# A change to a kernel

A Trainium2 kernel in raw Bass. Each change is traced through the code before it is run; then its result is given, and at the end why.

## The inputs

From the reference program:

~~~python
kernel_name = 'mk_gnn_preln_d2_gnn_r8_5d7da8'
~~~

The reference program's inputs, by name, type and shape:

~~~text
x: float32 [6250, 512]
src: int32 [100000]
dst: int32 [100000]
edge_attr_4: float32 [100000, 4]
edge_attr_8: float32 [100000, 8]
L0_gnn_W0: float32 [512, 512]
L0_gnn_b0: float32 [512]
L0_gnn_lw0: float32 [512, 512]
L0_gnn_lb0: float32 [512]
L0_gnn_g0: float32 [512]
L0_gnn_be0: float32 [512]
L0_gnn_W1: float32 [512, 512]
L0_gnn_b1: float32 [512]
L0_gnn_lw1: float32 [512, 512]
L0_gnn_lb1: float32 [512]
L0_gnn_g1: float32 [512]
L0_gnn_be1: float32 [512]
L0_gnn_pw: float32 [512, 512]
L0_gnn_pb: float32 [512]
L1_gnn_W_up0: float32 [128, 128]
L1_gnn_W_up1: float32 [128, 128]
L1_gnn_W_mlp1: float32 [8, 64]
L1_gnn_W_mlp2: float32 [64, 64]
L1_gnn_W_mlp3: float32 [64, 64]
L1_gnn_W_mlp4: float32 [64, 512]
L1_gnn_W_out0: float32 [256, 128]
L1_gnn_W_out1: float32 [256, 128]
~~~

## The kernel

This version passes the check below. Parts that the changes do not touch are left out, as marked.

~~~python
from contextlib import ExitStack
import concourse.bass as bass
from concourse import mybir
P = 128
N, D, E = 6250, 512, 100000
NW = (N + P - 1) // P
NPAD = NW * P
TAIL = N - (NW - 1) * P
NT = 784
NG = NT // 2
NB = 8
NF = 4
NU = 4
KC = D // P
HID = 64
RB = 8
EPS = 1e-5
SILU_2MOM = 1.679177
AVG = 10.0
ALU = mybir.AluOpType
ACT = mybir.ActivationFunctionType
F32 = mybir.dt.float32
BF16 = mybir.dt.bfloat16
F16 = mybir.dt.float16
I32 = mybir.dt.int32
X = mybir.AxisListType.X
def build(nc, a, out):
    with ExitStack() as ctx:
        def sb(name, shape, dt=F32):
            return ctx.enter_context(nc.sbuf_tensor(name, shape, dt))
        def sem(name):
            return ctx.enter_context(nc.semaphore(name))
        def dram(name, shape, dt=F32):
            return nc.dram_tensor(name, shape, dt).ap()
        hid_d = dram("hid_d", (NG, P, P))
        tab_d = [dram("tab0_d", (NPAD, 2 * D), F16), dram("tab1_d", (NPAD, 2 * D), F16)]
        r0_d = dram("r0_d", (NPAD, D))
        x1_d = dram("x1_d", (NPAD, D))
        up_d = dram("up_d", (NPAD, D))
        ext_d = dram("ext_d", (2, NG))
        rng_d = dram("rng_d", (NW, 2), I32)
        bank = [ctx.enter_context(nc.psum_tensor(f"bank{i}", [P, D], F32)) for i in range(8)]
        src_i = sb("src_i", [P, NT], I32)
        dst_f = sb("dst_f", [P, NT])
        y_t = sb("y_t", [P, NT * 4])
        ident = sb("ident", [P, P])
        iota = sb("iota", [P, P])
        iota_w = sb("iota_w", [P, P])
        zeros = sb("zeros", [P, D], BF16)
        eps = sb("eps", [P, 1])
        rdeg = sb("rdeg", [P, NW])
        dinv = sb("dinv", [P, NW])
        dinv2 = sb("dinv2", [P, NW])
        rng = sb("rng", [1, 2 * NW], I32)
        dup = sb("dup", [P, 2, NW])
        dse = sb("dse", [P, 2, NW])
        rse = sb("rse", [P, 2, NW])
        bound = sb("bound", [P, 2, 8])
        dense_w = sb("dense_w", [P, 5, KC, D])
        W = {k: dense_w[:, i, :, :] for i, k in enumerate(("W0", "lw0", "W1", "lw1", "pw"))}
# ... lines 61 to 68 left out
        ring_h = ring[:, :].bitcast(F16).rearrange("p (b k n) -> p b k n", b=NB, k=2)
        ring_u = ring[:, 0:NU * 2 * D].rearrange("p (b k n) -> p b k n", b=NU, k=2)
        early = [ring[:, i * NT:(i + 1) * NT] for i in range(5)]
        dst_i, hi_i, lo_i = (t.bitcast(I32) for t in early[0:3])
        hi_f, lo_f = early[3:5]
        dst_g = ring[0:NG // 4, 5 * NT:5 * NT + 1024].bitcast(I32)
# ... lines 75 to 95 left out
        tn = sb("tn", [P, 2, D])
        t32 = sb("t32", [P, 2, D])
        tout = sb("tout", [P, 2, 2 * D], F16)
# ... lines 99 to 104 left out
        idx = sb("idx", [P, NB, 2], I32)
# ... lines 106 to 109 left out
        AT = sb("AT", [P, 8, P])
# ... lines 111 to 127 left out
        def s(name):
            return sem(name)
# ... lines 130 to 132 left out
        s_cst, s_wz, s_wsc, s_rcol = s("constants_ready"), s("weights_zeroed"), s("weights_scaled"), s("ranges_ready")
# ... lines 134 to 139 left out
        x_in = [s(f"x_in{i}") for i in range(2)]
# ... lines 141 to 144 left out
        n_g, n_t32, n_hi = s("norm_times_g"), s("norm_table_f32"), s("norm_table_high")
        def peeled(eng, stages):
            depth = max(d for d, _ in stages)
            for w in range(depth + 1):
                for d, f in stages:
                    if w - d >= 0:
                        f(w - d)
            with eng.Fori(depth + 1, NW) as w:
                for d, f in stages:
                    f(w - d)
            for w in range(NW, NW + depth):
                for d, f in stages:
                    if w - d < NW:
                        f(w - d)
        def after(eng, sm, w, per=1):
            if isinstance(w, int):
                if w > 0:
                    eng.wait_ge(sm, w * per)
            else:
                eng.wait_ge(sm, w * per)
        def looped(eng, body, n):
            body(0)
            with eng.Fori(1, n) as i:
                body(i)
        def rows(t, w):
            return t[w * P:(w + 1) * P, :] if isinstance(w, int) else t[bass.ds(w * P, P), :]
        def col(t, w):
            return t[:, w:w + 1] if isinstance(w, int) else t[:, bass.ds(w, 1)]
        def window_range(eng, w):
            at = w * 2
            if isinstance(w, int):
                la, ha = rng[0:1, at:at + 1], rng[0:1, at + 1:at + 2]
            else:
                la, ha = rng[0:1, bass.ds(at, 1)], rng[0:1, bass.ds(w * 2 + 1, 1)]
            return eng.value_load(la, min_val=0, max_val=NG - 2), eng.value_load(ha, min_val=2, max_val=NG)
        def pick(eng, sel, lo, hi, body):
            if hi - lo == 1:
                body(lo)
                return
            mid = (lo + hi) // 2
            with eng.If(sel < mid):
                pick(eng, sel, lo, mid, body)
            with eng.Else():
                pick(eng, sel, mid, hi, body)
        def over_windows(eng, window):
            window(0)
            window(1)
            with eng.Fori(2, NW - 1) as w:
                window(w)
            window(NW - 1)
        block = ctx.enter_context(nc.Block())
        def gcn_sems(L):
            names = ("used", "onehot", "arrived", "sum_done", "agg_ready", "self_in", "self_high", "self_done",
                     "turned", "at_a", "at_b", "dense_done", "y_read", "relu_done", "r_stored", "tab_stored",
                     "stats", "std", "scale", "tn", "t32", "high", "tout", "r0_in", "xs_ready", "xs_turned", "xT_ready",
                     "proj_done", "x_in", "x1_ready", "x1_stored", "h_ready", "h_turned", "hT_ready", "up_done",
                     "up_ready", "up_stored")
            S = {k: s(f"gcn{L}_{k}") for k in names}
            S["got"] = [s(f"gcn{L}_gathered{k}") for k in range(NF)]
            return S
        G = [gcn_sems(0), gcn_sems(1)]
        w_bank = [[bank[2], bank[3]], [bank[7], bank[5]]]
        m_bank = [bank[4], bank[6]]
        M = {k: s("tp_" + k) for k in (
            "idx_ready", "w_done", "w13", "t2", "q0", "p2", "u_used", "w_read", "onehot", "seg_done",
            "sum_done", "mA", "mB", "turned", "mT_a", "mT_b", "o_done", "x1_in", "out_ready", "stored")}
        M["got"] = [s(f"tp_gathered{k}") for k in range(NU)]
        M["hid_in"] = [s(f"tp_hidden_in{k}") for k in range(2)]
        @block.sync
        def _(sp):
            for t, k in ((src_i[:, :], "src_t"), (dst_i, "dst_t"), (dst_g, "dst_g"), (y_t[:, :], "ea_t")):
                sp.dma_start(t, a[k]).then_inc(s_edge, 16)
            for k in bia:
                sp.dma_start(bia[k][:, :], a[k].rearrange("(a d) -> a d", a=1).broadcast_to([P, D])).then_inc(s_small, 16)
            sp.dma_start(wup[:, 0, :], a["W_up0"]).then_inc(s_small, 16)
            sp.dma_start(wup[:, 1, :], a["W_up1"]).then_inc(s_small, 16)
            sp.dma_start(wo[:, 0:2, :], a["W_out0"].rearrange("(c p) n -> p c n", p=P)).then_inc(s_small, 16)
            sp.dma_start(wo[:, 2:4, :], a["W_out1"].rearrange("(c p) n -> p c n", p=P)).then_inc(s_small, 16)
            sp.wait_ge(s_wz, 3)
            for t, k, n in ((w1, "W_mlp1", RB), (w2, "W_mlp2", HID), (w3, "W_mlp3", HID)):
                for h in range(2):
                    sp.dma_start(t[h * n:(h + 1) * n, h * HID:(h + 1) * HID], a[k]).then_inc(s_small, 16)
            for h in range(2):
                for c, f in enumerate((0, 2, 1, 3)):
                    sp.dma_start(w4[h * HID:(h + 1) * HID, c * P:(c + 1) * P],
                                 a["W_mlp4"][:, f * P:(f + 1) * P]).then_inc(s_small, 16)
# ... lines 231 to 240 left out
            def load_x(j):
                for b in range(2):
                    if not isinstance(j, int) or j > 0:
                        sp.wait_ge(n_h, j * 2 - 1 + b)
                    sp.dma_start(xin[:, b, :], a["x"][bass.ds((j * 2 + b) * P, P), :]).then_inc(x_in[b], 16)
            def store_table(j):
                for b in range(2):
                    sp.wait_ge(n_out, j * 2 + 1 + b)
                    sp.dma_start(tab_d[0][bass.ds((j * 2 + b) * P, P), :], tout[:, b, :]).then_inc(t_st[b], 16)
            load_x(0)
            with sp.Fori(0, NW // 2 - 1) as j:
                load_x(j + 1)
                store_table(j)
            sp.wait_ge(n_h, NW - 2)
            sp.dma_start(xin[0:TAIL, 0, :], a["x"][N - TAIL:N, :]).then_inc(x_in[0], 16)
            store_table(NW // 2 - 1)
            sp.wait_ge(n_out, NW)
            sp.dma_start(tab_d[0][(NW - 1) * P:, :], tout[:, 0, :]).then_inc(t_st[0], 16)
            sp.wait_ge(t_st[0], 16 * (NW // 2 + 1))
            sp.wait_ge(t_st[1], 16 * (NW // 2))
            for L in range(2):
                S = G[L]
                def self_rows(w, S=S, L=L):
                    after(sp, S["self_done"], w)
                    sp.dma_start(tw[:, :], rows(tab_d[L], w)).then_inc(S["self_in"], 16)
                def store_r(w, S=S):
                    sp.wait_ge(S["relu_done"], w + 1)
                    sp.dma_start(rows(r0_d, w), r[:, :]).then_inc(S["r_stored"], 16)
                def store_tab(w, S=S):
                    sp.wait_ge(S["tout"], w + 1)
                    sp.dma_start(rows(tab_d[1], w), tout[:, 0, :]).then_inc(S["tab_stored"], 16)
                def load_r0(w, S=S):
                    after(sp, S["xs_ready"], w)
                    sp.dma_start(r0w[:, :], rows(r0_d, w)).then_inc(S["r0_in"], 16)
                def load_x(w, S=S):
                    after(sp, S["x1_ready"], w)
                    if isinstance(w, int) and w == NW - 1:
                        sp.dma_start(xw[0:TAIL, :], a["x"][N - TAIL:N, :]).then_inc(S["x_in"], 16)
                    else:
                        sp.dma_start(xw[:, :], rows(a["x"], w)).then_inc(S["x_in"], 16)
                def store_x1(w, S=S):
                    sp.wait_ge(S["x1_ready"], w + 1)
                    sp.dma_start(rows(x1_d, w), x1[:, :]).then_inc(S["x1_stored"], 16)
                def store_up(w, S=S):
                    sp.wait_ge(S["up_ready"], w + 1)
                    sp.dma_start(rows(up_d, w), uo[:, :]).then_inc(S["up_stored"], 16)
                c = sp.alloc_register(f"sp_gcn{L}_count")
                sp.reg_mov(c, 1)
                def relay(w, S=S, c=c):
                    lo, hi = window_range(sp, w)
                    with sp.Fori(lo, hi) as g:
                        n = sp.snap(c)
                        def arrived(b):
                            sp.wait_ge(S["got"][b], sp.snap((n + (NF - 1)) // NF * 32))
                            sp.nop().then_inc(S["arrived"], 1)
                            sp.reg_add(c, c, 1)
                        pick(sp, sp.snap(n % NF), 0, NF, arrived)
                def load_ef(j):
                    for b in range(2):
                        if not isinstance(j, int) or j > 0:
                            sp.wait_ge(m1, j * 2 - 1 + b)
                        sp.dma_start(ef[:, b, :], a["ef_t"][:, bass.ds((j * 2 + b) * D, D)]).then_inc(ef_in[b], 16)
                def store_hid(j):
                    for b in range(2):
                        sp.wait_ge(a3, j * 2 + 1 + b)
                        sp.dma_start(hid_d[bass.ds((j * 2 + b) * 4, 4), :, :].rearrange("g p e -> p g e"),
                                     hC[:, b, :].rearrange("p (g e) -> p g e", g=4)).then_inc(hid_out[b], 16)
                if L == 0:
                    peeled(sp, [(0, relay), (0, load_ef), (0, self_rows), (4, store_hid), (3, store_r), (3, store_tab)])
                    sp.wait_ge(S["r_stored"], 16 * NW)
                    sp.wait_ge(S["tab_stored"], 16 * NW)
                else:
                    peeled(sp, [(0, relay), (0, self_rows), (2, load_r0), (5, store_x1), (4, load_x), (7, store_up)])
                    sp.wait_ge(S["x1_stored"], 16 * NW)
                    sp.wait_ge(S["up_stored"], 16 * NW)
            sp.wait_ge(hid_out[0], 16 * (NG // 8))
            sp.wait_ge(hid_out[1], 16 * (NG // 8))
            c = sp.alloc_register("sp_tp_count")
            sp.reg_mov(c, 1)
            def hidden(w):
                lo, hi = window_range(sp, w)
                with sp.Fori(lo, hi) as g:
                    n = sp.snap(c)
                    def load(b):
                        sp.wait_ge(M["w_done"], n)
                        sp.reg_add(c, c, 1)
                        sp.dma_start(hid[:, b, :], hid_d[bass.ds(g, 1), :, :].rearrange("g p e -> p (g e)")).then_inc(
                            M["hid_in"][b], 16)
                    pick(sp, sp.snap(n % 2), 0, 2, load)
            def load_x1(w):
                after(sp, M["out_ready"], w)
                sp.dma_start(xw[:, :], rows(x1_d, w)).then_inc(M["x1_in"], 16)
            def store_out(w):
                sp.wait_ge(M["out_ready"], w + 1)
                if isinstance(w, int) and w == NW - 1:
                    sp.dma_start(out[N - TAIL:N, :], x1[0:TAIL, :]).then_inc(M["stored"], 16)
                else:
                    sp.dma_start(rows(out, w), x1[:, :]).then_inc(M["stored"], 16)
            peeled(sp, [(0, hidden), (2, store_out), (1, load_x1)])
            sp.wait_ge(M["stored"], 16 * NW)
        @block.gpsimd
        def _(g_):
            g_.iota(iota_i[:, :], [[1, P]], base=0, channel_multiplier=0).then_inc(s_cst, 1)
            g_.iota(pid_i[:, :], [[1, 1]], base=0, channel_multiplier=1).then_inc(s_cst, 1)
            g_.iota(asc_i[:, :], [[1, NG]], base=1, channel_multiplier=0).then_inc(s_cst, 1)
            g_.iota(wlo_i[:, :], [[1, 1]], base=0, channel_multiplier=P).then_inc(s_cst, 1)
            g_.memset(eps[:, :], EPS).then_inc(s_cst, 1)
            g_.memset(zeros[:, :], 0.0).then_inc(s_cst, 1)
            g_.memset(w1[:, :], 0.0).then_inc(s_wz, 1)
            g_.memset(w2[:, :], 0.0).then_inc(s_wz, 1)
            g_.memset(w3[:, :], 0.0).then_inc(s_wz, 1)
            def norm_tiles(j, bs):
                for b in bs:
                    g_.wait_ge(n_t, j * 2 + 1 + b)
                    g_.tensor_tensor(tn[:, b, :], tn[:, b, :], bia["g0"][:, :], ALU.mult).then_inc(n_g, 1)
                for b in bs:
                    g_.wait_ge(n_hi, j * 2 + 1 + b)
                    g_.tensor_tensor(tout[:, b, D:], t32[:, b, :], tout[:, b, 0:D], ALU.subtract).then_inc(n_out, 1)
            looped(g_, lambda j: norm_tiles(j, (0, 1)), NW // 2)
            norm_tiles(NW // 2, (0,))
            def gathers(S, table, name, buffers, ring_v, idx_t, idx_by_pool):
                c = g_.alloc_register(f"pool_{name}_count")
                g_.reg_mov(c, 1)
                d = g_.alloc_register(f"pool_{name}_issued")
                g_.reg_mov(d, 0)
                def body(w):
                    lo, hi = window_range(g_, w)
                    with g_.Fori(lo, hi) as g:
                        n = g_.snap(c)
                        if idx_by_pool:
                            g_.wait_ge(S["u_used"], n)
                        else:
                            g_.wait_ge(S["onehot"], n)
                            g_.reg_add(c, c, 1)
                            g_.wait_ge(S["arrived"], n)
                            g_.reg_add(d, d, 1)
                        def gather(b):
                            if idx_by_pool:
                                g_.tensor_copy(idx_t[:, b, :], src_i[:, bass.ds(g * 2, 2)]).then_inc(S["idx_ready"], 1)
                                g_.wait_ge(S["idx_ready"], c)
                                g_.reg_add(c, c, 1)
                            for k in range(2):
                                g_.indirect_dma_start(ring_v[:, b, k, :], None, table,
                                                      bass.IndirectOffsetOnAxis(idx_t[:, b, k:k + 1], 0)).then_inc(S["got"][b % len(S["got"])], 16)
                        pick(g_, g_.snap(n % buffers), 0, buffers, gather)
                peeled(g_, [(0, body)])
            g_.wait_ge(s_edge, 64)
            g_.wait_ge(s_rld, 16)
            g_.wait_ge(t_st[0], 16 * (NW // 2 + 1))
            g_.wait_ge(t_st[1], 16 * (NW // 2))
            gathers(G[0], tab_d[0], "gcn0", NB, ring_h, idx, False)
            g_.wait_ge(G[0]["tab_stored"], 16 * NW)
            gathers(G[1], tab_d[1], "gcn1", NB, ring_h, idx, False)
            g_.wait_ge(G[1]["up_stored"], 16 * NW)
            gathers(M, up_d, "tp", NU, ring_u, idx, True)
        @block.scalar
        def _(ac):
            ac.wait_ge(s_small, 16 * (len(bia) + 4 + 6 + 8))
            ac.mul(w1[:, :], w1[:, :], RB ** -0.5)
            for t in (w2, w3):
                ac.mul(t[:, :], t[:, :], SILU_2MOM * HID ** -0.5)
            ac.mul(w4[:, 0:3 * P], w4[:, 0:3 * P], SILU_2MOM * HID ** -0.5)
            ac.mul(w4[:, 3 * P:], w4[:, 3 * P:], SILU_2MOM * HID ** -0.5 * 3 ** -0.5)
            ac.mul(wup[:, :, :], wup[:, :, :], P ** -0.5)
            ac.mul(wo[:, :, :], wo[:, :, :], (2 * P) ** -0.5 / AVG)
            ac.drain()
            ac.nop().then_inc(s_wsc, 1)
            ac.wait_ge(deg_ready, 1)
            ac.activation(rdeg[:, :], rdeg[:, :], ACT.Sqrt).then_inc(deg_sq, 1)
            def norm_tiles(base, j, bs):
                for b in bs:
                    ac.wait_ge(n_st1, base + 1 + b)
                    ac.activation(mv[:, b, 2:3], mv[:, b, 1:2], ACT.Sqrt, bias=eps[:, 0:1]).then_inc(n_sd1, 1)
                for b in bs:
                    ac.wait_ge(n_rs1, base + 1 + b)
                    ac.activation(hrel[:, b, :], xin[:, b, :], ACT.Relu, bias=mv[:, b, 4:5],
                                  scale=mv[:, b, 3:4]).then_inc(n_h, 1)
                for b in bs:
                    ac.wait_ge(n_st2, base + 1 + b)
                    ac.activation(mv[:, b, 2:3], mv[:, b, 1:2], ACT.Sqrt, bias=eps[:, 0:1]).then_inc(n_sd2, 1)
                for b in bs:
                    ac.wait_ge(n_rs2, base + 1 + b)
                    ac.activation(tn[:, b, :], hrel[:, b, :], ACT.Identity, bias=mv[:, b, 4:5],
                                  scale=mv[:, b, 3:4]).then_inc(n_t, 1)
                for b in bs:
                    ac.wait_ge(n_t32, base + 1 + b)
                    after(ac, t_st[b], j, 16)
                    ac.copy(tout[:, b, 0:D], t32[:, b, :]).then_inc(n_hi, 1)
            looped(ac, lambda j: norm_tiles(j * 2, j, (0, 1)), NW // 2)
            norm_tiles(NW - 1, NW // 2, (0,))
            ac.wait_ge(s_rld, 16)
            for L in range(2):
                S = G[L]
                def self_high(w, S=S, L=L):
                    ac.wait_ge(S["self_in"], (w + 1) * 16)
                    after(ac, S["self_done"], w)
                    ac.mul(hw0[:, :], tw[:, 0:D], col(rse[:, L, :], w)).then_inc(S["self_high"], 1)
                def aggregate(w, S=S, L=L):
                    ac.wait_ge(S["sum_done"], w + 1)
                    after(ac, S["turned"], w)
                    ac.mul(agg[:, :], bank[0][:, :], col(dse[:, L, :], w)).then_inc(S["agg_ready"], 1)
                def copy_at(w, S=S):
                    ac.wait_ge(S["turned"], w + 1)
                    after(ac, S["dense_done"], w)
                    ac.copy(AT[:, 0:4, :], bank[1][:, :].rearrange("p (c n) -> p c n", c=4)).then_inc(S["at_a"], 1)
                def relu_r(w, S=S, L=L):
                    ac.wait_ge(S["y_read"], w + 1)
                    if L == 0:
                        after(ac, S["r_stored"], w, 16)
                    else:
                        after(ac, S["xs_ready"], w)
                    ac.activation(r[:, :], yb[:, :], ACT.Relu).then_inc(S["relu_done"], 1)
                def std(w, S=S):
                    ac.wait_ge(S["stats"], w + 1)
                    ac.activation(mv[:, 0, 2:3], mv[:, 0, 1:2], ACT.Sqrt, bias=eps[:, 0:1]).then_inc(S["std"], 1)
                def scaled(w, S=S):
                    ac.wait_ge(S["scale"], w + 1)
                    ac.activation(tn[:, 0, :], r[:, :], ACT.Identity, bias=mv[:, 0, 4:5],
                                  scale=mv[:, 0, 3:4]).then_inc(S["tn"], 1)
                def high(w, S=S):
                    ac.wait_ge(S["t32"], w + 1)
                    after(ac, S["tab_stored"], w, 16)
                    ac.copy(tout[:, 0, 0:D], t32[:, 0, :]).then_inc(S["high"], 1)
                def copy_xT(w, S=S):
                    ac.wait_ge(S["xs_turned"], w + 1)
                    after(ac, S["proj_done"], w)
                    ac.copy(xT[:, :, :], bank[4][:, :].rearrange("p (c n) -> p c n", c=4)).then_inc(S["xT_ready"], 1)
                def relu_h(w, S=S):
                    ac.wait_ge(S["scale"], w + 1)
                    after(ac, S["h_turned"], w)
                    ac.activation(hrel[:, 0, :], x1[:, :], ACT.Relu, bias=mv[:, 0, 4:5],
                                  scale=mv[:, 0, 3:4]).then_inc(S["h_ready"], 1)
                def copy_hT(w, S=S):
                    ac.wait_ge(S["h_turned"], w + 1)
                    after(ac, S["up_done"], w)
                    ac.copy(hT[:, :, :], bank[6][:, :].rearrange("p (c n) -> p c n", c=4)).then_inc(S["hT_ready"], 1)
                def up_out(w, S=S):
                    ac.wait_ge(S["up_done"], w + 1)
                    after(ac, S["up_stored"], w, 16)
                    ac.copy(uo[:, :], bank[7][:, :]).then_inc(S["up_ready"], 1)
                def act1(j):
                    for b in range(2):
                        ac.wait_ge(m1, j * 2 + 1 + b)
                        if not isinstance(j, int) or j > 0:
                            ac.wait_ge(m2, j * 2 - 1 + b)
                        ac.activation(hA[:, b, :], bank[4 + b][:, :], ACT.Silu).then_inc(a1, 1)
                def act2(j):
                    for b in range(2):
                        ac.wait_ge(m2, j * 2 + 1 + b)
                        if not isinstance(j, int) or j > 0:
                            ac.wait_ge(m3, j * 2 - 1 + b)
                        ac.activation(hB[:, b, :], bank[6 + b][:, :], ACT.Silu).then_inc(a2, 1)
                def act3(j):
                    for b in range(2):
                        after(ac, hid_out[b], j, 16)
                        ac.wait_ge(m3, j * 2 + 1 + b)
                        ac.activation(hC[:, b, :], bank[4 + b][:, :], ACT.Silu).then_inc(a3, 1)
# ... lines 498 to 510 left out
            def weigh(g):
                n = ac.snap(c)
                def pair(u):
# ... lines 514 to 516 left out
                    ac.drain()
                    ac.wait_ge(M["got"][u], ac.snap((n + (NU - 1)) // NU * 32))
                    for k in range(2):
                        ins = ac.mul(q0[:, b, k, :], ring_u[:, u, k, P:2 * P], yg[:, b, 4 * k + 1:4 * k + 2])
                    ins.then_inc(M["q0"], 1)
                    ac.wait_ge(M["w_done"], n + 2)
                    ac.wait_ge(M["u_used"], n + (NU - 1))
                    for k in range(2):
                        ins = ac.mul(w13[:, k, :], w_bank[k][0][:, 0:2 * P], yg[:, b, 4 * k:4 * k + 1])
# ... lines 526 to 535 left out
            def first_pair(w):
                lo, hi = window_range(ac, w)
                ac.reg_mov(lo_r, lo)
                ac.reg_mov(hi_r, hi)
                weigh(lo)
            def rest(w):
                with ac.Fori(ac.snap(lo_r) + 1, ac.snap(hi_r)) as g:
                    weigh(g)
            def keep_a(w):
                ac.wait_ge(M["sum_done"], w + 1)
                after(ac, M["turned"], w)
                ac.copy(mA[:, :], bank[0][:, :]).then_inc(M["mA"], 1)
            def copy_mT(w):
                ac.wait_ge(M["turned"], w + 1)
                after(ac, M["o_done"], w)
                ac.copy(mT[:, 0:4, :], bank[4][:, :].rearrange("p (c n) -> p c n", c=4)).then_inc(M["mT_a"], 1)
            def window(w):
                rest(w)
                if not isinstance(w, int) or w < NW - 1:
                    first_pair(w + 1)
                keep_a(w)
                copy_mT(w)
            first_pair(0)
            over_windows(ac, window)
        @block.vector
        def _(ve):
            ve.wait_ge(s_edge, 64)
            ve.tensor_scalar(hi_i[:, :], dst_i[:, :], 7, None, ALU.arith_shift_right)
            ve.tensor_scalar(lo_i[:, :], dst_i[:, :], 127, None, ALU.bitwise_and)
            ve.tensor_copy(dst_f[:, :], dst_i[:, :])
            for h in range(2):
                dg = dst_g[:, :].rearrange("p (q e) -> p q e", q=4)
                ve.tensor_reduce(ext[:, h, :], dg, X, ALU.min if h == 0 else ALU.max)
            ve.drain()
            ve.nop().then_inc(s_gext, 1)
            ve.tensor_copy(hi_f[:, :], hi_i[:, :])
            ve.tensor_copy(lo_f[:, :], lo_i[:, :])
            ve.wait_ge(s_cst, 6)
            ve.tensor_copy(iota[:, :], iota_i[:, :])
            ve.tensor_copy(pid[:, :], pid_i[:, :])
            ve.tensor_copy(asc[:, :], asc_i[:, :])
            ve.tensor_copy(wlo[:, :], wlo_i[:, :])
            ve.drain()
            ve.tensor_scalar(ident[:, :], iota[:, :], pid[:, 0:1], None, ALU.is_equal)
            ve.wait_ge(s_small, 16 * (len(bia) + 4 + 6 + 8))
            ve.tensor_tensor(bia["b0"][:, :], bia["b0"][:, :], bia["lb0"][:, :], ALU.add)
            ve.tensor_tensor(bia["b1"][:, :], bia["b1"][:, :], bia["lb1"][:, :], ALU.add)
            ve.wait_ge(s_extld, 16)
            ve.tensor_scalar(rcol[:, 4:5], wlo[:, :], float(P), None, ALU.add)
            ve.tensor_scalar(rtmp[:, :], asc[:, :], -1.0, float(NG + 1), ALU.mult, ALU.add)
            ve.drain()
            ve.scalar_tensor_tensor(out=rtmp2[:, :], in0=extb[:, 1, :], scalar=wlo[:, 0:1], in1=rtmp[:, :],
                                    op0=ALU.is_ge, op1=ALU.mult)
# ... lines 589 to 628 left out
            ve.wait_ge(deg_sum, 1)
            ve.tensor_scalar(rdeg[:, :], bank[6][:, 0:NW], 1.0, None, ALU.add).then_inc(deg_ready, 1)
            ve.wait_ge(deg_sq, 1)
            ve.reciprocal(dinv[:, :], rdeg[:, :])
# ... lines 633 to 638 left out
            ve.drain()
            ve.nop().then_inc(deg_ready, 1)
            def stats(src, b):
                ve.bn_stats(st[:, b, :], src)
                ve.drain()
                return ve.bn_aggr(mv[:, b, 0:2], st[:, b, :])
            def scale(b, dcol=None):
                ve.reciprocal(mv[:, b, 3:4], mv[:, b, 2:3])
                ve.drain()
                if dcol is not None:
                    ve.tensor_tensor(mv[:, b, 3:4], mv[:, b, 3:4], dcol, ALU.mult)
                    ve.drain()
                return ve.scalar_tensor_tensor(out=mv[:, b, 4:5], in0=mv[:, b, 0:1], scalar=-1.0, in1=mv[:, b, 3:4],
                                               op0=ALU.mult, op1=ALU.mult)
            def affine(b, dst, g, be, dcol):
                ve.tensor_tensor(tn[:, b, :], tn[:, b, :], g[:, :], ALU.mult)
                ve.drain()
                return ve.scalar_tensor_tensor(out=dst, in0=be[:, :], scalar=dcol, in1=tn[:, b, :],
                                               op0=ALU.mult, op1=ALU.add)
            def norm_tiles(base, j, bs):
                for b in bs:
                    ve.wait_ge(x_in[b], (j + 1) * 16)
                    stats(xin[:, b, :], b).then_inc(n_st1, 1)
                for b in bs:
                    ve.wait_ge(n_sd1, base + 1 + b)
                    scale(b).then_inc(n_rs1, 1)
                for b in bs:
                    ve.wait_ge(n_h, base + 1 + b)
                    stats(hrel[:, b, :], b).then_inc(n_st2, 1)
                for b in bs:
                    ve.wait_ge(n_sd2, base + 1 + b)
                    scale(b, col(dup[:, 0, :], base + b)).then_inc(n_rs2, 1)
                for b in bs:
                    ve.wait_ge(n_g, base + 1 + b)
                    if not isinstance(j, int) or j > 0:
                        ve.wait_ge(n_out, base - 1 + b)
                    ve.scalar_tensor_tensor(out=t32[:, b, :], in0=bia["be0"][:, :], scalar=col(dup[:, 0, :], base + b),
                                            in1=tn[:, b, :], op0=ALU.mult, op1=ALU.add).then_inc(n_t32, 1)
            looped(ve, lambda j: norm_tiles(j * 2, j, (0, 1)), NW // 2)
            norm_tiles(NW - 1, NW // 2, (0,))
            ve.wait_ge(s_rld, 16)
            for L in range(2):
                S = G[L]
                c = ve.alloc_register(f"dve_gcn{L}_count")
                ve.reg_mov(c, 1)
                ve.tensor_copy(iota_w[:, :], iota[:, :])
                def onehots(w, S=S, c=c):
                    lo, hi = window_range(ve, w)
                    ve.drain()
                    with ve.Fori(lo, hi) as g:
                        n = ve.snap(c)
                        ve.wait_ge(S["used"], n)
                        ve.tensor_copy(idx[:, bass.ds(n % NB, 1), :].rearrange("p b k -> p (b k)"),
                                       src_i[:, bass.ds(g * 2, 2)])
                        ve.tensor_tensor(ohp[:, bass.ds(n % NB, 1), :, :].rearrange("p b k e -> p (b k) e"),
                                         iota_w[:, :].unsqueeze(1).broadcast_to([P, 2, P]),
                                         dst_f[:, bass.ds(g * 2, 2)].unsqueeze(2).broadcast_to([P, 2, P]),
                                         ALU.is_equal).then_inc(S["onehot"], 1)
                        ve.reg_add(c, c, 1)
                    ve.drain()
                    ve.tensor_scalar(iota_w[:, :], iota_w[:, :], float(P), None, ALU.add)
                def self_rows(w, S=S, L=L):
                    ve.wait_ge(S["self_high"], w + 1)
                    after(ve, S["turned"], w)
                    ve.scalar_tensor_tensor(out=hw[:, :], in0=tw[:, D:], scalar=col(rse[:, L, :], w), in1=hw0[:, :],
                                            op0=ALU.mult, op1=ALU.add)
                    ve.drain()
                    ve.wait_ge(S["agg_ready"], w + 1)
                    ve.scalar_tensor_tensor(out=agg[:, :], in0=hw[:, :], scalar=col(dinv2, w), in1=agg[:, :],
                                            op0=ALU.mult, op1=ALU.add).then_inc(S["self_done"], 1)
                def copy_at(w, S=S):
                    ve.wait_ge(S["turned"], w + 1)
                    after(ve, S["dense_done"], w)
                    ve.tensor_copy(AT[:, 4:8, :], bank[2][:, :].rearrange("p (c n) -> p c n", c=4)).then_inc(S["at_b"], 1)
                def add_bias(w, S=S, L=L):
                    ve.wait_ge(S["dense_done"], w + 1)
                    after(ve, S["relu_done"], w)
                    ve.tensor_tensor(yb[:, :], bank[3][:, :], bia["b0" if L == 0 else "b1"][:, :],
                                     ALU.add).then_inc(S["y_read"], 1)
                def second_norm(w, S=S):
                    ve.wait_ge(S["relu_done"], w + 1)
                    stats(r[:, :], 0).then_inc(S["stats"], 1)
                    ve.wait_ge(S["std"], w + 1)
                    scale(0, col(dup[:, 1, :], w)).then_inc(S["scale"], 1)
                    ve.wait_ge(S["tn"], w + 1)
                    affine(0, t32[:, 0, :], bia["g1"], bia["be1"], col(dup[:, 1, :], w)).then_inc(S["t32"], 1)
                    ve.wait_ge(S["high"], w + 1)
                    ve.tensor_tensor(tout[:, 0, D:], t32[:, 0, :], tout[:, 0, 0:D], ALU.subtract).then_inc(S["tout"], 1)
                def project_in(w, S=S):
                    ve.wait_ge(S["relu_done"], w + 1)
                    ve.wait_ge(S["r0_in"], (w + 1) * 16)
                    after(ve, S["xs_turned"], w)
                    ve.tensor_tensor(xs[:, :], r[:, :], r0w[:, :], ALU.add).then_inc(S["xs_ready"], 1)
                def residual(w, S=S):
                    ve.wait_ge(S["x_in"], (w + 1) * 16)
                    ve.wait_ge(S["proj_done"], w + 1)
                    after(ve, S["x1_stored"], w, 16)
                    after(ve, S["h_ready"], w)
                    ve.tensor_tensor(x1[:, :], bank[5][:, :], bia["pb"][:, :], ALU.add)
                    ve.drain()
                    ve.tensor_tensor(x1[:, :], x1[:, :], xw[:, :], ALU.add).then_inc(S["x1_ready"], 1)
                    ve.drain()
                    stats(x1[:, :], 0).then_inc(S["stats"], 1)
                    ve.wait_ge(S["std"], w + 1)
                    scale(0).then_inc(S["scale"], 1)
                if L == 0:
                    peeled(ve, [(0, onehots), (2, copy_at), (1, self_rows), (3, add_bias), (3, second_norm)])
# ... lines 746 to 790 left out
            def first_pair(w):
                lo, hi = window_range(ve, w)
                ve.reg_mov(lo_r, lo)
                ve.reg_mov(hi_r, hi)
                messages(lo)
            def rest(w):
                with ve.Fori(ve.snap(lo_r) + 1, ve.snap(hi_r)) as g:
                    messages(g)
                ve.drain()
                ve.tensor_scalar(iota_w[:, :], iota_w[:, :], float(P), None, ALU.add)
                ve.drain()
            def keep_b(w):
                ve.wait_ge(M["sum_done"], w + 1)
                after(ve, M["turned"], w)
                ve.tensor_copy(mB[:, :], bank[1][:, :]).then_inc(M["mB"], 1)
            def copy_mT(w):
                ve.wait_ge(M["turned"], w + 1)
                after(ve, M["o_done"], w)
                ve.tensor_copy(mT[:, 4:8, :], m_bank[1][:, :].rearrange("p (c n) -> p c n", c=4)).then_inc(M["mT_b"], 1)
            def finish(w):
                ve.wait_ge(M["x1_in"], (w + 1) * 16)
                ve.wait_ge(M["o_done"], w + 1)
                after(ve, M["stored"], w, 16)
                ve.tensor_tensor(x1[:, 0:P], xw[:, 0:P], bank[6][:, 0:P], ALU.add)
                ve.tensor_tensor(x1[:, P:].rearrange("p (v m) -> p v m", m=3), xw[:, P:].rearrange("p (v m) -> p v m", m=3),
                                 bank[6][:, P:].rearrange("p (m v) -> p v m", m=3), ALU.add).then_inc(M["out_ready"], 1)
            def window(w):
                rest(w)
                if not isinstance(w, int) or w > 0:
                    finish(w - 1)
                if not isinstance(w, int) or w < NW - 1:
                    first_pair(w + 1)
                keep_b(w)
                copy_mT(w)
# ... lines 825 to 829 left out
        def _(pe):
            pe.wait_ge(s_wsc, 1)
            def touch(t, n, start):
                return pe.matmul(t, zeros[:, 0:P], zeros[:, 0:n], start=start, stop=not start, skip_group_check=True)
            def degrees(j, b):
                pe.wait_ge(oh_rdy, j * 2 + 1 + b)
                for t in range(8):
                    ins = pe.matmul(bank[6][:, 0:NW], ohl[:, b, t, :], ohh[:, b, t, :], start=False, stop=False,
                                    skip_group_check=True)
                ins.then_inc(oh_used, 1)
            def histogram(j):
                degrees(j, 0)
                degrees(j, 1)
            touch(bank[6][:, 0:NW], NW, True)
            looped(pe, histogram, NT // 16)
            touch(bank[6][:, 0:NW], NW, False).then_inc(deg_sum, 1)
            pe.wait_ge(s_big, 16 * len(W))
            pe.wait_ge(deg_ready, 1)
            pe.wait_ge(s_rld, 16)
            for L in range(2):
                S = G[L]
                WC, WL = (W["W0"], W["lw0"]) if L == 0 else (W["W1"], W["lw1"])
                c = pe.alloc_register(f"pe_gcn{L}_count")
                pe.reg_mov(c, 1)
                pe.nop().then_inc(S["used"], NB)
                pe.nop().then_inc(S["arrived"], NF)
                def edge_sum(w, S=S, c=c):
                    lo, hi = window_range(pe, w)
                    after(pe, S["agg_ready"], w)
                    touch(bank[0][:, :], D, True)
                    with pe.Fori(lo, hi) as g:
                        n = pe.snap(c)
                        pe.wait_ge(S["arrived"], n + NF)
                        at = pe.snap(n % NB * 2)
                        for k in range(2):
                            for h in range(2):
                                ins = pe.matmul(bank[0][:, :], ohp_k[:, bass.ds(at + k, 1), :].rearrange("p b n -> p (b n)"),
                                                ring_k[:, bass.ds((at + k) * 2 + h, 1), :].rearrange("p b n -> p (b n)"),
                                                start=False, stop=False, skip_group_check=True)
                        ins.then_inc(S["used"], 1)
                        pe.reg_add(c, c, 1)
                    touch(bank[0][:, :], D, False).then_inc(S["sum_done"], 1)
                def turn(w, S=S):
                    pe.wait_ge(S["self_done"], w + 1)
                    after(pe, S["at_a"], w)
                    after(pe, S["at_b"], w)
                    for i in range(8):
                        sr = (agg if i < 4 else hw)[:, (i % 4) * P:(i % 4 + 1) * P]
                        ins = pe.transpose(bank[1 + i // 4][:, (i % 4) * P:(i % 4 + 1) * P], sr, ident[:, :])
                    ins.then_inc(S["turned"], 1)
                def dense(w, S=S, WC=WC, WL=WL):
                    pe.wait_ge(S["at_a"], w + 1)
                    pe.wait_ge(S["at_b"], w + 1)
                    after(pe, S["y_read"], w)
                    for i in range(8):
                        ins = pe.matmul(bank[3][:, :], AT[:, i, :], (WC if i < 4 else WL)[:, i % 4, :],
                                        start=(i == 0), stop=(i == 7))
                    ins.then_inc(S["dense_done"], 1)
                def turn_xs(w, S=S):
                    pe.wait_ge(S["xs_ready"], w + 1)
                    after(pe, S["xT_ready"], w)
                    for i in range(4):
                        ins = pe.transpose(bank[4][:, i * P:(i + 1) * P], xs[:, i * P:(i + 1) * P], ident[:, :])
                    ins.then_inc(S["xs_turned"], 1)
                def project(w, S=S):
                    pe.wait_ge(S["xT_ready"], w + 1)
                    after(pe, S["x1_ready"], w)
                    for i in range(4):
                        ins = pe.matmul(bank[5][:, :], xT[:, i, :], W["pw"][:, i, :], start=(i == 0), stop=(i == 3))
                    ins.then_inc(S["proj_done"], 1)
                def turn_h(w, S=S):
                    pe.wait_ge(S["h_ready"], w + 1)
                    after(pe, S["hT_ready"], w)
                    for i in range(4):
                        sr = hrel[:, 0, 0:P] if i == 0 else hrel[:, 0, P:].rearrange("p (u m) -> p m u", m=3)[:, i - 1, :]
                        ins = pe.transpose(bank[6][:, i * P:(i + 1) * P], sr, ident[:, :])
                    ins.then_inc(S["h_turned"], 1)
                def up(w, S=S):
                    pe.wait_ge(S["hT_ready"], w + 1)
                    after(pe, S["up_ready"], w)
                    for i in range(4):
                        ins = pe.matmul(bank[7][:, i * P:(i + 1) * P], hT[:, i, :], wup[:, min(i, 1), :], start=True, stop=True)
                    ins.then_inc(S["up_done"], 1)
                def layer1(j):
                    for b in range(2):
# ... lines 915 to 920 left out
                def layer2(j):
                    for b in range(2):
                        pe.wait_ge(a1, j * 2 + 1 + b)
                        if not isinstance(j, int) or j > 0:
                            pe.wait_ge(a2, j * 2 - 1 + b)
                        pe.matmul(bank[6 + b][:, :], w2[:, :], hA[:, b, :], start=True, stop=True).then_inc(m2, 1)
# ... lines 927 to 986 left out
            def weights_ahead():
                n = pe.snap(c)
                def step(b):
                    edge_weights(n, b)
                    sum_pair(n - 1, 1 - b)
                pick(pe, pe.snap(n % 2), 0, 2, step)
                pe.reg_add(c, c, 1)
            def window(w):
                lo, hi = window_range(pe, w)
                after(pe, M["mA"], w)
                after(pe, M["mB"], w)
                touch(bank[0][:, :], D, True)
                touch(bank[1][:, :], D, True)
                if not isinstance(w, int) or w > 0:
                    turn_m(w - 1)
                with pe.Fori(lo + 1, hi) as g:
                    weights_ahead()
                if not isinstance(w, int) or w > 0:
                    out_product(w - 1)
                if not isinstance(w, int) or w < NW - 1:
                    weights_ahead()
                else:
                    n = pe.snap(c)
                    pick(pe, pe.snap(n % 2), 0, 2, lambda b: sum_pair(n - 1, 1 - b))
                touch(bank[0][:, :], D, False)
                touch(bank[1][:, :], D, False).then_inc(M["sum_done"], 1)
# ... lines 1013 to 1017 left out
_SHORT = {"W0": "L0_gnn_W0", "b0": "L0_gnn_b0", "lb0": "L0_gnn_lb0", "g0": "L0_gnn_g0", "be0": "L0_gnn_be0",
# ... lines 1019 to 1022 left out
def kernel(**inputs):
# ... lines 1024 to 1041 left out
    for name, v in laid.items():
        v = _np.ascontiguousarray(v)
        arrays[f"in_{name}_dram"] = v
        args[name] = nc.dram_tensor(f"in_{name}_dram", v.shape, _mybir.dt.from_np(v.dtype), kind="ExternalInput").ap()
    out = nc.dram_tensor("out_0_dram", (N, D), _mybir.dt.float32, kind="ExternalOutput").ap()
# ... lines 1047 to 1050 left out
~~~

## The check

Each version is built for the chip and then run in the instruction-level simulator with its race detector on. The run must end, and the outputs must be finite and agree with the reference within bounds. A version can fail by a data race, a semaphore race, a deadlock, NaN or inf, wrong values, a read of memory that it has not written, or a refusal by the build. The simulator fills memory that was never written with NaN and refuses most reads of bytes that still belong to an earlier tile.

## Change 1, to the kernel above

~~~diff
--- before.py
+++ after.py
@@ -9,7 +9,6 @@
 NT = 784
 NG = NT // 2
 NB = 8
-NF = 4
 NU = 4
 KC = D // P
 HID = 64
@@ -40,7 +39,7 @@
         ext_d = dram("ext_d", (2, NG))
         rng_d = dram("rng_d", (NW, 2), I32)
         bank = [ctx.enter_context(nc.psum_tensor(f"bank{i}", [P, D], F32)) for i in range(8)]
-        src_i = sb("src_i", [P, NT], I32)
+        src_i = sb("src_i", [P, NT + 2], I32)
         dst_f = sb("dst_f", [P, NT])
         y_t = sb("y_t", [P, NT * 4])
         ident = sb("ident", [P, P])
@@ -194,13 +193,15 @@
             window(NW - 1)
         block = ctx.enter_context(nc.Block())
         def gcn_sems(L):
-            names = ("used", "onehot", "arrived", "sum_done", "agg_ready", "self_in", "self_high", "self_done",
-                     "turned", "at_a", "at_b", "dense_done", "y_read", "relu_done", "r_stored", "tab_stored",
-                     "stats", "std", "scale", "tn", "t32", "high", "tout", "r0_in", "xs_ready", "xs_turned", "xT_ready",
-                     "proj_done", "x_in", "x1_ready", "x1_stored", "h_ready", "h_turned", "hT_ready", "up_done",
-                     "up_ready", "up_stored")
+            names = ("used", "idx_ready", "onehot", "arrived", "sum_done", "agg_ready", "self_in", "self_high",
+                     "self_done", "turned", "at_a", "at_b", "dense_done", "y_read", "relu_done", "stats", "std", "scale")
+            if L == 0:
+                names += ("r_stored", "tab_stored", "tn", "t32", "high", "tout")
+            else:
+                names += ("r0_in", "xs_ready", "xs_turned", "xT_ready", "proj_done", "x_in", "x1_ready", "x1_stored",
+                          "h_ready", "h_turned", "hT_ready", "up_done", "up_ready", "up_stored")
             S = {k: s(f"gcn{L}_{k}") for k in names}
-            S["got"] = [s(f"gcn{L}_gathered{k}") for k in range(NF)]
+            S["got"] = [s(f"gcn{L}_gathered{k}") for k in range(NB)]
             return S
         G = [gcn_sems(0), gcn_sems(1)]
         w_bank = [[bank[2], bank[3]], [bank[7], bank[5]]]
@@ -212,7 +213,7 @@
         M["hid_in"] = [s(f"tp_hidden_in{k}") for k in range(2)]
         @block.sync
         def _(sp):
-            for t, k in ((src_i[:, :], "src_t"), (dst_i, "dst_t"), (dst_g, "dst_g"), (y_t[:, :], "ea_t")):
+            for t, k in ((src_i[:, 0:NT], "src_t"), (dst_i, "dst_t"), (dst_g, "dst_g"), (y_t[:, :], "ea_t")):
                 sp.dma_start(t, a[k]).then_inc(s_edge, 16)
             for k in bia:
                 sp.dma_start(bia[k][:, :], a[k].rearrange("(a d) -> a d", a=1).broadcast_to([P, D])).then_inc(s_small, 16)
@@ -291,10 +292,10 @@
                     with sp.Fori(lo, hi) as g:
                         n = sp.snap(c)
                         def arrived(b):
-                            sp.wait_ge(S["got"][b], sp.snap((n + (NF - 1)) // NF * 32))
+                            sp.wait_ge(S["got"][b], sp.snap((n + (NB - 1)) // NB * 32))
                             sp.nop().then_inc(S["arrived"], 1)
                             sp.reg_add(c, c, 1)
-                        pick(sp, sp.snap(n % NF), 0, NF, arrived)
+                        pick(sp, sp.snap(n % NB), 0, NB, arrived)
                 def load_ef(j):
                     for b in range(2):
                         if not isinstance(j, int) or j > 0:
@@ -346,6 +347,7 @@
             g_.iota(wlo_i[:, :], [[1, 1]], base=0, channel_multiplier=P).then_inc(s_cst, 1)
             g_.memset(eps[:, :], EPS).then_inc(s_cst, 1)
             g_.memset(zeros[:, :], 0.0).then_inc(s_cst, 1)
+            g_.memset(src_i[:, NT:], 0).then_inc(s_cst, 1)
             g_.memset(w1[:, :], 0.0).then_inc(s_wz, 1)
             g_.memset(w2[:, :], 0.0).then_inc(s_wz, 1)
             g_.memset(w3[:, :], 0.0).then_inc(s_wz, 1)
@@ -358,41 +360,63 @@
                     g_.tensor_tensor(tout[:, b, D:], t32[:, b, :], tout[:, b, 0:D], ALU.subtract).then_inc(n_out, 1)
             looped(g_, lambda j: norm_tiles(j, (0, 1)), NW // 2)
             norm_tiles(NW // 2, (0,))
-            def gathers(S, table, name, buffers, ring_v, idx_t, idx_by_pool):
+            def gathers(S, table, name, buffers, ring_v, idx_t):
                 c = g_.alloc_register(f"pool_{name}_count")
                 g_.reg_mov(c, 1)
-                d = g_.alloc_register(f"pool_{name}_issued")
-                g_.reg_mov(d, 0)
                 def body(w):
                     lo, hi = window_range(g_, w)
                     with g_.Fori(lo, hi) as g:
                         n = g_.snap(c)
-                        if idx_by_pool:
-                            g_.wait_ge(S["u_used"], n)
-                        else:
-                            g_.wait_ge(S["onehot"], n)
+                        g_.wait_ge(S["u_used"], n)
+                        def gather(b):
+                            g_.tensor_copy(idx_t[:, b, :], src_i[:, bass.ds(g * 2, 2)]).then_inc(S["idx_ready"], 1)
+                            g_.wait_ge(S["idx_ready"], c)
                             g_.reg_add(c, c, 1)
-                            g_.wait_ge(S["arrived"], n)
-                            g_.reg_add(d, d, 1)
-                        def gather(b):
-                            if idx_by_pool:
-                                g_.tensor_copy(idx_t[:, b, :], src_i[:, bass.ds(g * 2, 2)]).then_inc(S["idx_ready"], 1)
-                                g_.wait_ge(S["idx_ready"], c)
-                                g_.reg_add(c, c, 1)
                             for k in range(2):
                                 g_.indirect_dma_start(ring_v[:, b, k, :], None, table,
-                                                      bass.IndirectOffsetOnAxis(idx_t[:, b, k:k + 1], 0)).then_inc(S["got"][b % len(S["got"])], 16)
+                                                      bass.IndirectOffsetOnAxis(idx_t[:, b, k:k + 1], 0)).then_inc(S["got"][b], 16)
                         pick(g_, g_.snap(n % buffers), 0, buffers, gather)
+                peeled(g_, [(0, body)])
+            def gathers_ahead(S, table, name):
+                c = g_.alloc_register(f"pool_{name}_count")
+                g_.reg_mov(c, 1)
+                d = g_.alloc_register(f"pool_{name}_copied")
+                g_.reg_mov(d, 0)
+                def body(w):
+                    lo, hi = window_range(g_, w)
+                    n = g_.snap(c)
+                    slot, first = g_.snap(n % NB), g_.snap(lo * 2)
+                    if not isinstance(w, int) or w > 0:
+                        g_.wait_ge(S["idx_ready"], g_.snap(d))
+                    g_.reg_add(d, d, 1)
+                    g_.wait_ge(S["used"], n)
+                    g_.tensor_copy(idx[:, bass.ds(slot, 1), :].rearrange("p b k -> p (b k)"),
+                                   src_i[:, bass.ds(first, 2)]).then_inc(S["idx_ready"], 1)
+                    with g_.Fori(lo, hi) as g:
+                        n = g_.snap(c)
+                        copied, following, ahead = g_.snap(d), g_.snap(n + 1), g_.snap(g * 2 + 2)
+                        def gather(b):
+                            def row(k):
+                                g_.indirect_dma_start(ring_h[:, b, k, :], None, table,
+                                                      bass.IndirectOffsetOnAxis(idx[:, b, k:k + 1], 0)).then_inc(S["got"][b], 16)
+                            g_.wait_ge(S["idx_ready"], copied)
+                            g_.reg_add(d, d, 1)
+                            row(0)
+                            g_.wait_ge(S["used"], following)
+                            g_.reg_add(c, c, 1)
+                            g_.tensor_copy(idx[:, (b + 1) % NB, :], src_i[:, bass.ds(ahead, 2)]).then_inc(S["idx_ready"], 1)
+                            row(1)
+                        pick(g_, g_.snap(n % NB), 0, NB, gather)
                 peeled(g_, [(0, body)])
             g_.wait_ge(s_edge, 64)
             g_.wait_ge(s_rld, 16)
             g_.wait_ge(t_st[0], 16 * (NW // 2 + 1))
             g_.wait_ge(t_st[1], 16 * (NW // 2))
-            gathers(G[0], tab_d[0], "gcn0", NB, ring_h, idx, False)
+            gathers_ahead(G[0], tab_d[0], "gcn0")
             g_.wait_ge(G[0]["tab_stored"], 16 * NW)
-            gathers(G[1], tab_d[1], "gcn1", NB, ring_h, idx, False)
+            gathers_ahead(G[1], tab_d[1], "gcn1")
             g_.wait_ge(G[1]["up_stored"], 16 * NW)
-            gathers(M, up_d, "tp", NU, ring_u, idx, True)
+            gathers(M, up_d, "tp", NU, ring_u, idx)
         @block.scalar
         def _(ac):
             ac.wait_ge(s_small, 16 * (len(bia) + 4 + 6 + 8))
@@ -570,7 +594,7 @@
             ve.nop().then_inc(s_gext, 1)
             ve.tensor_copy(hi_f[:, :], hi_i[:, :])
             ve.tensor_copy(lo_f[:, :], lo_i[:, :])
-            ve.wait_ge(s_cst, 6)
+            ve.wait_ge(s_cst, 7)
             ve.tensor_copy(iota[:, :], iota_i[:, :])
             ve.tensor_copy(pid[:, :], pid_i[:, :])
             ve.tensor_copy(asc[:, :], asc_i[:, :])
@@ -688,8 +712,6 @@
                     with ve.Fori(lo, hi) as g:
                         n = ve.snap(c)
                         ve.wait_ge(S["used"], n)
-                        ve.tensor_copy(idx[:, bass.ds(n % NB, 1), :].rearrange("p b k -> p (b k)"),
-                                       src_i[:, bass.ds(g * 2, 2)])
                         ve.tensor_tensor(ohp[:, bass.ds(n % NB, 1), :, :].rearrange("p b k e -> p (b k) e"),
                                          iota_w[:, :].unsqueeze(1).broadcast_to([P, 2, P]),
                                          dst_f[:, bass.ds(g * 2, 2)].unsqueeze(2).broadcast_to([P, 2, P]),
@@ -852,14 +874,14 @@
                 c = pe.alloc_register(f"pe_gcn{L}_count")
                 pe.reg_mov(c, 1)
                 pe.nop().then_inc(S["used"], NB)
-                pe.nop().then_inc(S["arrived"], NF)
                 def edge_sum(w, S=S, c=c):
                     lo, hi = window_range(pe, w)
                     after(pe, S["agg_ready"], w)
                     touch(bank[0][:, :], D, True)
                     with pe.Fori(lo, hi) as g:
                         n = pe.snap(c)
-                        pe.wait_ge(S["arrived"], n + NF)
+                        pe.wait_ge(S["arrived"], n)
+                        pe.wait_ge(S["onehot"], n)
                         at = pe.snap(n % NB * 2)
                         for k in range(2):
                             for h in range(2):
~~~

### Trace

1. The diff, hunk by hunk.
   - `NF = 4` is deleted.
   - `src_i` grows from `NT` to `NT + 2` int32 columns.
   - `gcn_sems` splits its names by layer, adds `idx_ready`, and gives `got` `NB` entries.
   - The load of `src_i` targets `src_i[:, 0:NT]`.
   - `relay` on SP counts modulo `NB` instead of `NF`.
   - Pool gains `memset(src_i[:, NT:], 0)` with a seventh `s_cst` increment.
   - `gathers` keeps only its M form. New `gathers_ahead` writes `idx` on Pool, one group ahead, for both GCN layers.
   - DVE waits `s_cst` 7 and loses its `idx` copy in `onehots`.
   - PE drops the `arrived` preload, and waits `arrived` n and `onehot` n.

2. Names and semaphore count. Before, each layer had 37 names and 4 `got`, 82 in all. Now 18 are common: layer 0 has 18+6+8 = 32 and layer 1 has 18+14+8 = 40, 72 in all. The Trainium skill gives 256 hardware semaphores per core; the total falls. Is a dropped key still looked up? Most lookups sit inside stage bodies and run only when the stage is called. `relu_r` takes `r_stored` only for `L == 0` and `xs_ready` otherwise. SP's L=0 list uses `r_stored`, `tab_stored`, `tout`, all present; its L=1 list uses `r0_in`, `xs_ready`, `x1_stored`, `x_in`, `up_stored`, all present. DVE's `second_norm` is listed for L=0. Some L=1 lists are left out. In the printed lists every key exists.

3. `src_i` columns. Group g reads columns 2g and 2g+1; the prefetch reads `ahead = g * 2 + 2`. With hi at most `NG` = 392, the last g is 391, so the prefetch reads 784..785, inside 786. `first = lo * 2` is at most 780. The DMA writes 0..783 and the memset 784..785, so nothing is unwritten. Is the memset ordered before Pool's later copy? DVE waits `s_cst` 7, then goes on to the norms, whose semaphores lead through ScalarE's `n_t` to Pool's `n_t` wait, and the gathers follow it in Pool's stream. Closed by `ve.wait_ge(s_cst, 7)`. The DMA side closes at `g_.wait_ge(s_edge, 64)`. `src_i` itself grows by 8 bytes per partition.

4. `got` and `relay`. Group n uses b = n%8; both rows post 16 to `got[b]`. Trip n=1: b=1, threshold (1+7)//8*32 = 32. n=8: b=0, 15//8 = 1, 32. n=9: b=1, 64. n=17: 96. These match 32 per use. Can group 9's increments mix with group 1's wait? Row 0 of group 9 comes after `used` >= 9, meaning PE finished group 1, which had waited `arrived` 1, which SP posts after its own wait on `got[1]`. Increment and wait are ordered, and full multiples are awaited, as the Trainium skill's page on DMA bandwidth and descriptors requires of DMA semaphores.

5. `gathers_ahead` counters. Window 0: c=1, d=0; the `idx_ready` wait is skipped, d becomes 1, `used` >= 1 is met by PE's nop of 8, and slot 1 is copied (`idx_ready` 1). Trip n=1: copied=1, wait 1, d=2, row 0, wait `used` >= 2, c=2, copy to slot 2 (`idx_ready` 2), row 1. Trip n=8: b=0, wait 8, row 0, wait `used` >= 9, copy slot 1, row 1. After ten trips d=11, c=11 and eleven copies have been issued. Window 1 waits `idx_ready` >= 11, sets d=12 and rewrites slot 11%8=3 with the columns of its own `lo`. The previous prefetch had put `hi` columns there; windows may share a group, so the rewrite is needed, and the wait orders the two writes. The next trip waits 12. Stale indices are excluded by `g_.wait_ge(S["idx_ready"], copied)`.

6. Overwriting `idx` or the ring too early. The copy for group n+1 goes to the slot of group n-7. `used` >= n+1 with a preload of 8 means n-7 groups are complete, so that gather has landed and its indices were consumed. Row 0 of group n writes a ring slot freed by `used` >= n, waited one trip earlier as `following` or at window start. Row 1 writes the same slot number. At trip 9: `used` >= 9 was waited in trip 8, so group 1 is done. Closed.

7. Deadlock. Does waiting between the two rows hold up something PE needs? Group n's row 1 waits on group n-7, whose two rows were already issued. PE's group n-7 also needs `onehot` n-7, for which DVE waits `used` n-7 (group n-15), and `arrived` n-7 from SP. At a window boundary, PE's `edge_sum(w)` needs `agg_ready` >= w. `aggregate(w-1)` needs `turned` >= w-1, hence `self_done` >= w-1: DVE's `self_rows(w-2)`, in its iteration w-1 before `onehots(w)`. SP issued `self_rows(w-2)` before entering `relay(w)`. Every edge points to earlier work. The last prefetch of a window waits on at most a group of that window or earlier. No cycle.

8. Waits that vanished. Pool no longer waits `onehot` or `arrived`. `onehot` had carried `idx`, now Pool's own, and the one-hots for PE, now under `pe.wait_ge(S["onehot"], n)`. Did `onehot` also protect the ring's `early` aliases (`dst_i`, `hi_f`, `dst_g`)? DVE runs `ve.drain()` after the degree stage and before the norms, and Pool reaches its gathers only after norm semaphores that descend from DVE. Part of the degree code is left out, but the drain follows it. The `arrived` throttle held four groups in flight; now `used` holds about eight, 16 gathers of 128 rows. At 16 B per descriptor that is 16*128*16 = 32 KiB a side, before completion entries, over 16 partitions of a 16 KiB carveout: well within it.

9. Layer change. Layer 1's `used` preload is a PE nop, which the Trainium skill says is no completion signal. Pool still waits `tab_stored` 16*NW, reached only after all layer 0 sums, so ring and slots are free. Layer 0's final prefetch into slot (T+1)%8 is not waited on by its own semaphore. Could it clash with a layer 1 or M copy? Both are Pool copies over the same partitions, so each Q7 core rewrites only what it wrote itself, and the skill's GPSIMD page makes a core start the next instruction after finishing its share. Row 1's gather and the whole of `tab_stored` or `up_stored` also lie between. A detector demanding a semaphore here remains a small possibility.

10. PE and operands. PE's `arrived` now starts at 0 and `n` starts at 1, so the removed `NF` offset cancels. Pool's copies are int32 SBUF to SBUF, with no PSUM. M's `gathers` indexes `S["got"][b]` with NU=4 buffers and four entries, the same result as the modulo. Several more snapped values live on Pool; nothing printed bounds them tightly.

11. Forecast. No certain fault emerges. The riskiest new access is the prefetch write to `idx[:, (b + 1) % NB, :]`, closed by `g_.wait_ge(S["used"], following)` and the `copied` wait. Residual risks are the unwaited last prefetch and register use. The version is expected to pass.

Verdict before the run: it passes the check (chance of passing: 85 in 100).

### Result

The version failed with a data race.

~~~text
RaceCondition: Single-core race (core 0)
WRITE(idx) without proper synchronization with prior op WRITE(idx) which is Pool instruction #1481, but this WRITE is only synchronized with Pool instructions through #1478.
Prior Instruction I-3021 :  PL TensorCopy out=[dt.int32@idx_set+2:[[16, 128], [1, 2]]] in=[dt.int32@src_i_set:R[Pool_tmp_3028][[786, 128], [1, 2]]]  update:S[gcn0_idx_ready]++1
Current Instruction I-3231 :  PL TensorCopy out=[dt.int32@idx_set:R[Pool_tmp_3244][[16, 128], [1, 2]]] in=[dt.int32@src_i_set:R[Pool_tmp_3236][[786, 128], [1, 2]]]  update:S[gcn1_idx_ready]++1
~~~

## Trying a fix

Step 9 found this: I-3021 is layer 0's prefetch, I-3231 layer 1's opening copy. Pool's #1481 is unwaited; knowledge stops at #1478. After peeled, wait gcn0_idx_ready for d. The helper also serves G[1], covering its last prefetch before M.

~~~diff
--- before.py
+++ after.py
@@ -409,4 +409,5 @@
                         pick(g_, g_.snap(n % NB), 0, NB, gather)
                 peeled(g_, [(0, body)])
+                g_.wait_ge(S["idx_ready"], g_.snap(d))
             g_.wait_ge(s_edge, 64)
             g_.wait_ge(s_rld, 16)
~~~

After T groups in NW windows, d equals T + NW, exactly the copies issued, so the closing wait covers the last prefetch and cannot ask for too much. Its copy depends only on a group whose gathers are already issued, so no deadlock arises. Both layer changes are covered. Remaining risks are one more snapped register and a fault in layer 1 or M that the first race hid. Chance of passing: 88 in 100.

The patched version passed the check.

The run confirms that no race is left over `idx` in either GCN layer; the patched version was not run on a chip. The patch cures the fault for the check by adding the missing wait, and the one-ahead prefetch stays whole. It gives up only that Pool could go on to its wait for `tab_stored` or `up_stored` with its last copy still open. The G[1] half was not tested alone, so its need is not proven.

## Why change 1 failed

The deciding rule comes from the message: order on Pool's own queue does not count as synchronization between two writes of the same bytes, so the later write needs a wait that covers the earlier one's completion, or an explicit drain between the two. Before the change DVE wrote `idx` in both layers, and `ve.drain()` after each window's loop stood between those writes.

A chip is likely unharmed (not run): both copies start at partition 0, so each Q7 core rewrites its own bytes, in strict FIFO order per Q7. The checker is stricter here.

On a chip. Only the checker objects to this; by the code and the pages no harm to the result on a chip follows (not run).

The trace in hindsight. Step 9 went wrong. It found the very pair, then closed it with per-core order and "Row 1's gather and the whole of `tab_stored` or `up_stored` also lie between". The per-core part is a chip argument, and the check includes a race detector, which the step left as only "a small possibility". Issuing row 1 after the copy does not show that the copy completed, and `tab_stored` descends from the gathers of real groups, none of which reads what this last copy wrote.

The code showed the detector's need: `g_.wait_ge(S["idx_ready"], copied)` and the wait at later window starts order each Pool copy before its gather or before the next copy, and only the layer end lacked one. Step 11 kept "the unwaited last prefetch" among its residual risks, but said that no certain fault emerges and still forecast a pass.

By the same rule, layer 1's last prefetch against M's `idx_t` copy would likely be reported next (not run). The patched version orders it too, since its wait ends every `gathers_ahead` call.

To carry over. When a change adds a one-ahead prefetch into a buffer that later phases reuse, check that more than queue order, such as a wait on its completion semaphore, stands between the last prefetch, which nobody consumes, and the next phase's write of that slot, even on the same Pool queue.
